# A change to a kernel

A Trainium2 kernel in raw Bass. Each change is traced through the code before it is run; then its result is given, and at the end why.

## The inputs

The reference program's inputs, by name, type and shape:

~~~text
x: float32 [1250, 1024]
src: int32 [41250]
dst: int32 [41250]
edge_weight: float32 [41250]
L0_gnn_bias: float32 [1024]
L0_mix_W_qkv: float32 [1024, 3072]
L0_mix_qn_w: float32 [1024]
L0_mix_kn_w: float32 [1024]
L0_mix_W_out: float32 [1024, 1024]
L0_mix_b_out: float32 [1024]
L0_ffn_norm_scale: float32 [1024]
L0_ffn_gate_w: float32 [1024, 8]
L0_ffn_gate_b: float32 [8]
L0_ffn_mlp1_w: float32 [8, 1024, 512]
L0_ffn_mlp1_b: float32 [8, 512]
L0_ffn_mlp2_w: float32 [8, 256, 1024]
L0_ffn_mlp2_b: float32 [8, 1024]
~~~

## The kernel

This version passes the check below. Parts that the changes do not touch are left out, as marked.

~~~python
from contextlib import ExitStack
import concourse.bass as bass
from concourse import mybir
F32 = mybir.dt.float32
F16 = mybir.dt.float16
I32 = mybir.dt.int32
U32 = mybir.dt.uint32
ALU = mybir.AluOpType
ACT = mybir.ActivationFunctionType
AX = mybir.AxisListType
ENG = mybir.EngineType
P = 128
N, D = 1250, 1024
TT = 125
NT = N // TT
KT = D // P
HEADS = 16
PAIRS = HEADS // 2
AT_UNITS = PAIRS * NT // 2
# ... lines 20 to 27 left out
KV_GROUPS = 4 * (NT - 2)
GROUPS = -(-(CHUNKS + WINDOWS - 1) // G)
STEPS = (GROUPS + 2) * G
Q_GROUPS = GROUPS - KV_GROUPS
# ... lines 32 to 58 left out
def build_gps_layer(nc, x, edges, gnn_bias, w_qkv, qn_w, kn_w, w_flat, b_out,
# ... lines 60 to 64 left out
    with ExitStack() as ctx:
        arena = ctx.enter_context(nc.sbuf_tensor("arena", [P, TOP // 4], F32))
# ... lines 67 to 69 left out
        sem = lambda name: ctx.enter_context(nc.semaphore(name))
# ... lines 71 to 96 left out
        S = Place(S_AT, TOP)
# ... lines 98 to 104 left out
        ks_sum = S([PAIRS]); ks_inv = S([PAIRS])
# ... lines 106 to 121 left out
        kvn = tail([PAIRS, P])
        kvt = tail([2, PAIRS * P], F16)
# ... lines 124 to 143 left out
        w_first = C([3]); w_last = C([3]); ends_i = C([3, 2], I32); n_win = C([3]); first = C([3])
# ... lines 145 to 156 left out
        vt_ = [B([PAIRS, 130], F16) for _ in range(2)]
# ... lines 158 to 227 left out
        kv_zero = sem("kv_zero"); kvn_ready = sem("kvn_ready"); kvt_psum = sem("kvt_psum"); kvt_hi = sem("kvt_hi"); kvt_ready = sem("kvt_ready")
# ... lines 229 to 297 left out
        for n in range(Q_GROUPS):
            Q_AT[divmod((n + 1) * 11 * KT // Q_GROUPS - 1, KT)] = KV_GROUPS + n
# ... lines 300 to 442 left out
            def load_mixed(i):
                h = i % 2
                sp.wait_ge(base_out[h], 32 * (i // 2))
                tile_dma(sp, xm[h], x_rows[i], xm_in[h])
            store_mixed(0)
            load_mixed(2)
            for i in range(2, NT):
                store_mixed(i - 1)
                next_quarters(quarters(i, 0, 1))
                if i + 1 < NT:
                    load_mixed(i + 1)
                next_quarters(quarters(i, 1))
            def load_bias(e, s):
                at = e % 3 * BIAS
                sp.dma_start(bias[:, at:at + 2 * HID], mlp1_b[e * 2 * HID:(e + 1) * 2 * HID].partition_broadcast(P)).then_inc(s, 16)
                sp.dma_start(bias[:, at + 2 * HID:at + BIAS], mlp2_b[e * D:(e + 1) * D].partition_broadcast(P)).then_inc(s, 16)
            sp.wait_ge(mix_mm, 2 * NT)
            load_expert(0, w_slot_in)
            load_bias(0, w_slot_in)
            store_mixed(NT - 1)
            sp.wait_ge(w_slot_in, 128)
            sp.sem_inc(expert_ready, 1)
            for h in range(2):
                sp.wait_ge(base_out[h], 16 * NT)
                sp.wait_ge(t_out[h], 16 * NT)
            sp.wait_ge(spare_in, 16)
            for h in range(2):
                sp.wait_ge(quarter_out[h], 16 * QUARTERS)
            sp.sem_inc(t_whole, 1)
            sp.wait_ge(gate_done, START + NT)
            sp.wait_ge(row_in[1], 16)
            for e in (1, 2):
                if e == 2:
                    sp.wait_ge(prob_mm, 1)
                load_expert(e, w_slot_in)
                load_bias(e, w_slot_in)
                sp.wait_ge(w_slot_in, 128 * (e + 1))
                sp.sem_inc(expert_ready, 1)
            sp.wait_ge(count_in, 1)
            for e in range(3, E):
                done = sp.value_load(base_i[0:1, e - 2:e - 1], min_val=1, max_val=BLOCKS)
                sp.wait_ge(y_ready, START + done)
                load_expert(e, w_slot_in)
                load_bias(e, w_slot_in)
                sp.wait_ge(w_slot_in, 128 * (e + 1))
                sp.sem_inc(expert_ready, 1)
            sp.wait_ge(y_added, 16 * BLOCKS)
        @block.gpsimd
        def _(pool):
            st = Steps(pool, pool_step)
            for s in (at_done,):
                pool.sem_inc(s, START)
            st.done(pool.memset(ident, 0.0))
            pool.affine_select(out=ident, in_=ident, pattern=[[-1, P]], compare_op=ALU.not_equal, fill=1.0,
                               base=0, channel_multiplier=1).then_inc(consts, 1)
            pool.memset(ones, 1.0).then_inc(consts, 1)
            st.done(pool.memset(upper, 1.0))
            pool.affine_select(out=upper, in_=upper, pattern=[[1, P]], compare_op=ALU.is_gt, fill=0.0,
                               base=0, channel_multiplier=-1).then_inc(consts, 1)
            pool.iota(step_iota, [[1, STEPS]], base=0, channel_multiplier=0,
                      allow_small_or_imprecise_dtypes=True).then_inc(consts, 1)
            pool.iota(col_iota, [[1, P], [0, 2]], base=0, channel_multiplier=0,
                      allow_small_or_imprecise_dtypes=True).then_inc(consts, 1)
            pool.memset(zeros, 0.0).then_inc(consts, 1)
            for tile_, v in ((eps_x, EPS_LN / (SX * SX)), (eps_k, EPS_Q * 65536.0), (eps_den, 64e-12 * EPS_Q * SD * SD),
                             (eps_b, EPS_LN), (eps_t, EPS_T / (ST * ST))):
                pool.memset(tile_, v).then_inc(consts, 1)
            pool.wait_ge(consts, 11)
            pool.wait_ge(table_done, 1)
            for k in range(KT):
                pool.memset(w_acc[:, k * D:(k + 1) * D], 0.0).then_inc(acc_zero, 1)
            pool.wait_ge(kv_mm, 4 * NT)
            pool.memset(kvn, 0.0).then_inc(kv_zero, 1)
            pool.wait_ge(kv_used, START + NT)
            pool.wait_ge(piece_done, 2 * EARLY)
            pool.memset(qss, 0.0).then_inc(kv_zero, 1)
            st.done(pool.memset(head_mask, 0.0))
            for a in (0, 64):
                pool.memset(head_mask[a:a + 64, a:a + 64], 1.0).then_inc(kv_zero, 1)
            def query_lo(unit):
# ... lines 523 to 534 stand in the diff
            for j in range(PAIRS):
                attend_lo(j, 0, j)
            pool.wait_ge(mixc_in, 80)
            pool.tensor_tensor(bias_b, bias_b, tm[1], ALU.add).then_inc(mixc_ready, 1)
            pool.wait_ge(mixc_ready, 1)
            def mix_in(i, h, t):
                pool.wait_ge(xm_in[h], 32 * (t + 1))
                pool.tensor_tensor(xm[h][0:TT], xm[h][0:TT], bias_b[0:TT], ALU.add).then_inc(xb_ready, 1)
            def mix_out(i, h):
                pool.wait_ge(t_ready, i + 1)
                pool.tensor_tensor(xm[h][0:TT], xm[h][0:TT], xn2[0:TT], ALU.add).then_inc(base_ready, 1)
            mix_in(0, 0, 0)
            for j in range(4):
                attend_lo(j, 1, PAIRS + j)
            mix_in(1, 1, 0)
            for j in (4, 5):
                attend_lo(j, 1, PAIRS + j)
            mix_out(0, 0)
            for j in (6, 7):
                attend_lo(j, 1, PAIRS + j)
            mix_in(2, 0, 1)
# ... lines 556 to 564 stand in the diff
            pool.iota(e_iota, [[0, NT], [1, E]], base=0, channel_multiplier=0, allow_small_or_imprecise_dtypes=True).then_inc(rank_iota, 1)
            pool.iota(place_iota, [[1, P]], base=0, channel_multiplier=0, allow_small_or_imprecise_dtypes=True).then_inc(rank_iota, 1)
            mix_out(NT - 3, 1)
            mix_out(NT - 2, 0)
            mix_in(NT - 1, 1, NT // 2 - 1)
            mix_out(NT - 1, 1)
            pool.wait_ge(mix_mm, 2 * NT)
            for tile_, pattern, mult in ((b_iota, [[1, BLOCKS]], 0), (token_f, [[TT, NT]], 1), (spare_row, [[1, 1]], 1)):
                pool.iota(tile_, pattern, base=1 if tile_ is token_f else N + 1 if tile_ is spare_row else 0, channel_multiplier=mult,
                          allow_small_or_imprecise_dtypes=True).then_inc(route_iota, 1)
            for e in range(E - 1):
                for c, at in enumerate(([o // 2 for o in slot_off], [0, BIAS, 2 * BIAS])):
                    pool.memset(moves[:, c, e:e + 1], float(at[(e + 1) % 3] - at[e % 3])).then_inc(route_iota, 1)
            pool.wait_ge(tokens_ready, 1)
            pool.wait_ge(t_whole, 1)
            def gather(b, s):
                pool.tensor_copy(row_idx[s], tok_of[:, bass.ds(b, 1)]).then_inc(idx_ready, 1)
                pool.wait_ge(idx_ready, b + 1)
                apart(pool)
                pool.indirect_dma_start(out=rows[s], out_offset=None, in_=t_dram,
                                        in_offset=bass.IndirectOffsetOnAxis(ap=row_idx[s], axis=0)).then_inc(row_in[s], 16)
            def add_block(b, s):
                pool.tensor_copy(to_idx[s], to_of[:, bass.ds(b, 1)]).then_inc(to_ready, 1)
                pool.wait_ge(to_ready, b + 1)
                pool.wait_ge(y_scaled, b + 1)
                if not (isinstance(b, int) and b == 0):
                    pool.wait_ge(y_added, 16 * b)
                apart(pool)
                pool.indirect_dma_start(out=out, out_offset=bass.IndirectOffsetOnAxis(ap=to_idx[s], axis=0), in_=ysb[s], in_offset=None,
                                        compute_op=ALU.add).then_inc(y_added, 16)
            for b in range(4):
                gather(b, b)
            pool.wait_ge(p_ready, 1)
            for b in range(2):
                pool.wait_ge(rt_psum, b + 1)
                gather(b + 4, b)
            for b in range(2, 4):
                pool.wait_ge(rt_psum, b + 1)
                gather(b + 4, b)
                add_block(b - 2, b % 2)
            with pool.Fori(1, (BLOCKS - 7) // 4) as t:
                for h in range(4):
                    pool.wait_ge(rt_psum, 4 * t + h + 1)
                    gather(4 * t + h + 4, h)
                    add_block(4 * t + h - 2, h % 2)
            for b in range((BLOCKS - 7) // 4 * 4, BLOCKS - 4):
                pool.wait_ge(rt_psum, b + 1)
                gather(b + 4, b % 4)
                add_block(b - 2, b % 2)
            for b in range(BLOCKS - 6, BLOCKS):
                add_block(b, b % 2)
            pool.wait_ge(y_added, 16 * BLOCKS)
        @block.tensor
        def _(pe):
            for s in (kv_used, gate_mm):
                pe.sem_inc(s, START)
            pe.wait_ge(consts, 11)
            rows_of = [P, P, LAST_ROWS]
            def first_counts():
                pe.wait_ge(table_step, 1)
                for r in range(3):
                    for q in range(r):
                        pe.matmul(bank[7][:, r:r + 1], ones[0:rows_of[q], :], n_win[0:rows_of[q], q:q + 1], start=(q == 0), stop=False)
                    mm = pe.matmul(bank[7][:, r:r + 1], upper[0:rows_of[r], :], n_win[0:rows_of[r], r:r + 1], start=(r == 0), stop=True)
                mm.then_inc(table_mm, 1)
            def table_column(c, b):
                terms = ((dst8, src_hi), (lo_c,), (ew_hi, ew_lo), (None,))[c]
                for r in range(3):
                    n = rows_of[r]
                    for term in terms:
                        lhs, rhs = (ones16[0:n, :], win_pick) if c == 3 else (term[0:n, r, :], pick)
                        mm = pe.matmul(bank[b][:, 0:STEPS], lhs, rhs[0:n, r, :], start=(r == 0 and term is terms[0]), stop=(r == 2 and term is terms[-1]))
                mm.then_inc(table_mm, 1)
            def xt_half(i, half):
                o = bank[xt_bank(i, half)]
                for k in range(4):
                    mm = pe.transpose(o[:, k * TT:(k + 1) * TT], xs[i % 4][0:TT, (4 * half + k) * P:(4 * half + k + 1) * P], ident[0:TT, 0:TT])
                mm.then_inc(xt_psum, 1)
            def kv_unit(i, b, c0, lower=None):
                for k in range(KT):
# ... lines 645 to 652 left out
            def kv_sums():
                for p in range(PAIRS):
# ... lines 655 to 658 left out
            def step_slots(n):
                _, slot = nc.values_load_multi_w_load_instructions(
                    slot_at[0:1, bass.ds(n * G, G)], engines=(ENG.PE,), min_val=0, max_val=(G - 1) * P,
                    skip_runtime_bounds_check_because="the windows of a group are consecutive")
# ... lines 663 to 739 left out
            def kv_turn():
                pe.wait_ge(kvn_ready, 1)
                for p in range(PAIRS):
# ... lines 743 to 766 left out
            def q_units(t, first=False, last=False):
                for u in range(6):
# ... lines 769 to 782 left out
                    if first and u == 0:
# ... lines 784 to 787 left out
                    if first and u == 2:
# ... lines 789 to 796 left out
            q_units(0, first=True)
# ... lines 798 to 825 left out
            ahead = [(0, 1), (1, 0), (1, 1)]
            for j in range(4, PAIRS + 4):
                attend_unit(j % PAIRS, j // PAIRS, j)
                if j < 10:
                    i, half = ahead[(j - 4) // 2]
                    graph_part(i, (bank[0:2], bank[6:8])[i], half, 4 * (j % 2), 4 * (j % 2) + 4)
            pe.wait_ge(at_done, START + PAIRS)
            for i, half in ((0, 0), (0, 1), (1, 0), (1, 1)):
                attend_unit(4 + 2 * i + half, 1, PAIRS + 4 + 2 * i + half)
                attend_part(0, i, (bank[0:2], bank[6:8])[i], half, 0, 8)
            def mix_tile(i, h, t, attend=True):
                for half in range(2):
                    pe.wait_ge(x1_half, 2 * i - 1 + half)
                    if attend:
                        attend_unit(4 * h + half, t + 1, PAIRS * (t + 1) + 4 * h + half)
                    graph_part(i, bank[0:2], half, 0, KT)
                if h == 0:
                    pe.wait_ge(at_done, START + PAIRS * (t + 1))
                for half in range(2):
                    if attend:
                        j = 4 * h + 2 + half
                        attend_unit(j, t + 1, PAIRS * (t + 1) + j)
# ... lines 848 to 921 left out
            def expert_block(b, s, q, first=False, last=False):
# ... lines 923 to 928 left out
                if not first:
                    act_T(b - 1)
                up(b, s, off, 1)
                if not first:
# ... lines 933 to 935 left out
            expert_block(0, 0, 0, first=True)
# ... lines 937 to 944 left out
        def _(act_e):
# ... lines 946 to 1101 left out
            def query_hi(unit):
                g, j = divmod(unit, PAIRS)
# ... lines 1104 to 1108 left out
            def attend_hi(j, g, unit):
                if unit + 2 < AT_UNITS:
# ... lines 1111 to 1113 left out
            def q_turn(t, first=False, last=False):
                for u in range(6):
# ... lines 1116 to 1119 left out
                    for group in q_groups(6 * t + u):
                        zero_windows(group + 1)
# ... lines 1122 to 1125 left out
                    if first and u == 3:
# ... lines 1127 to 1140 left out
            q_turn(0, first=True)
# ... lines 1142 to 1161 left out
            for j in range(4, PAIRS):
                attend_hi(j, 0, j)
            for j in range(6):
                attend_hi(j, 1, PAIRS + j)
# ... lines 1166 to 1168 left out
            for j in range(6, PAIRS):
                attend_hi(j, 1, PAIRS + j)
            tt_copy(0)
            for i in range(2, NT - 2):
                t, h = divmod(i, 2)
                qs = list(quarters(i))
                attend_hi(4 * h, t + 1, PAIRS * (t + 1) + 4 * h)
                mix_sqrt(i - 1, 1 - h)
                for j in range(1, 4):
                    quarter_split(qs[j - 1])
                    attend_hi(4 * h + j, t + 1, PAIRS * (t + 1) + 4 * h + j)
# ... lines 1180 to 1191 left out
            def row_hi(b, s, first=False):
                a_.wait_ge(rt_psum, b + 1)
                if not first:
# ... lines 1195 to 1208 left out
            row_hi(0, 0, first=True)
            row_hi(1, 1, first=True)
# ... lines 1211 to 1228 left out
        def _(v):
# ... lines 1230 to 1255 left out
            def window_picks():
                v.wait_ge(table_mm, 1)
                st.done(v.tensor_copy(first, bank[7][:, 0:3]))
                v.tensor_tensor(past, first, n_win, ALU.add)
                st.done(v.tensor_tensor(shift, w_first, first, ALU.subtract))
                for r in range(3):
                    st.done(v.tensor_scalar(pick[:, r, :], step_iota, first[:, r:r + 1], None, ALU.is_ge))
# ... lines 1263 to 1309 left out
            def make(n):
                s = n % 2
                cols = lambda a: a[:, n * G:(n + 1) * G].rearrange("p (a j) -> p a j", j=2).unsqueeze(2).to_broadcast([P, G // 2, P, 2])
                key_hot = pairs_of(one_hot[s][:, 1, :])
                v.tensor_tensor(key_hot, columns, cols(key16), ALU.is_equal).then_inc(hot_key, 1)
                v.tensor_tensor(pairs_of(one_hot[s][:, 0, :]), columns, cols(lo16), ALU.is_equal)
                v.wait_ge(hot_key, 2 * n + 1)
                v.tensor_tensor(pairs_of(one_hot[s][:, 2, :]), key_hot, cols(wlo), ALU.mult).then_inc(hot_key, 1)
                v.wait_ge(hot_key, 2 * n + 2)
                v.tensor_tensor(key_hot, key_hot, cols(whi16), ALU.mult).then_inc(hot_ready, 1)
            def accumulate(n):
                s = n % 2
                _, at = nc.values_load_multi_w_load_instructions(
                    base_at[0:1, bass.ds(n, 1)], engines=(ENG.DVE,), min_val=0, max_val=(WINDOWS - G) * P,
                    skip_runtime_bounds_check_because="the table clips the first window of a group to WINDOWS - G")
                v.wait_ge(step_mm, n + 1)
                v.wait_ge(acc_done, START + n)
                v.tensor_tensor(w_acc[:, bass.ds(at[0], G * P)], windows[:, :], w_acc[:, bass.ds(at[0], G * P)], ALU.add).then_inc(acc_done, 1)
            def accumulate_make(n):
                accumulate(n)
                if n + 2 < GROUPS:
                    make(n + 2)
# ... lines 1332 to 1349 left out
            def norm_of_k(i):
# ... lines 1351 to 1353 left out
                st.done(v.tensor_scalar(vt_[0][0:TT, :, P], ones[0:TT, 0:PAIRS], tiny[0:TT, 5:6], None, ALU.mult))
                v.scalar_tensor_tensor(vt_[1][0:TT, :, P], ones[0:TT, 0:PAIRS], tiny[0:TT, 5:6], vt_[0][0:TT, :, P], ALU.mult, ALU.subtract).then_inc(k_rs, 1)
# ... lines 1356 to 1364 left out
            v.wait_ge(knw_in, 16)
            k_weighted(0, 0)
            wkv_part_lo(5)
            k_low(0, 0)
            wkv_part_lo(6)
            k_weighted(0, 1)
            k_sum()
            wkv_part_lo(7)
            for half in range(2):
                xt_lo_half(1, half)
            k_low(0, 1)
            norm_of_k(0)
            for c in range(2):
                v_half(0, c)
            window_counts()
            row_variance(2)
            row_scale(2)
            k_weighted(1, 0)
            k_low(1, 0)
            window_picks()
            row_variance(3)
            hs = halves(1)
            k_weighted(1, 1)
            k_sum()
            piece_lo(hs[0])
            k_low(1, 1)
            norm_of_k(1)
            row_scale(3)
            xt_lo_half(2, 0)
            piece_lo(hs[1])
            read_windows()
            v_half(1, 0)
            for n in hs[2:4]:
                piece_lo(n)
            xt_lo_half(2, 1)
            read_keys()
            make(0)
            v_half(1, 1)
            make(1)
            v.wait_ge(acc_zero, KT)
            for i in range(2, NT):
                n, hs = 4 * (i - 2), halves(i)
                k_weighted(i, 0)
                piece_lo(hs[0])
                k_low(i, 0)
                accumulate(n)
                make(n + 2)
                piece_lo(hs[1])
                k_weighted(i, 1)
                k_sum()
                if i + 2 < NT:
                    row_variance(i + 2)
                accumulate(n + 1)
                k_low(i, 1)
                norm_of_k(i)
                if i + 2 < NT:
                    row_scale(i + 2)
                if i + 1 < NT:
                    xt_lo_half(i + 1, 0)
                piece_lo(hs[2])
                make(n + 3)
                v_half(i, 0)
                accumulate(n + 2)
                if i + 1 < NT:
                    xt_lo_half(i + 1, 1)
                piece_lo(hs[3])
                make(n + 4)
                v_half(i, 1)
                accumulate(n + 3)
                piece_lo(hs[4])
                make(n + 5)
            v.wait_ge(qn_in, 16)
            v.tensor_scalar(qnw, qnw, SD / SW, None, ALU.mult).then_inc(qn_ready, 1)
            def key_sums():
                v.wait_ge(kv_used, START + NT)
                for b in range(3):
                    n = min(3, PAIRS - 3 * b)
                    ins = v.tensor_scalar(ks_sum[:, 3 * b:3 * b + n], bank[3 + b][:, 0:390].rearrange("p (a b) -> p a b", b=130)[:, 0:n, P], 2.0 ** -12, 1e-30,
                                          ALU.mult, ALU.max)
                st.done(ins)
# ... lines 1445 to 1450 stand in the diff
                    for r0 in (0, 64):
                        ins = v.tensor_tensor(kvn[r0:r0 + 64, 3 * b:3 * b + n, r0:r0 + 64],
                                              bank[3 + b][r0:r0 + 64, 0:390].rearrange("p (a b) -> p a b", b=130)[:, 0:n, r0:r0 + 64],
                                              ks_inv[r0:r0 + 64, 3 * b:3 * b + n].unsqueeze(2).to_broadcast([64, n, 64]), ALU.mult)
                ins.then_inc(kvn_ready, 1)
            def kvt_lo():
                for b in range(2):
                    c = slice(4 * b * P, 4 * (b + 1) * P)
                    v.wait_ge(kvt_hi, b + 1)
                    ins = v.tensor_tensor(kvt[:, 1, c], bank[3 + b][:, :], kvt[:, 0, c], ALU.subtract)
                ins.then_inc(kvt_ready, 1)
            def fold_lo(n):
                k, half = divmod(n, 2)
                c = slice(half * 512, half * 512 + 512)
                v.wait_ge(m_hi, n + 1)
                v.scalar_tensor_tensor(wo[:, 1, k, c], bank[fold_bank(n)][:, :], FOLD, wo[:, 0, k, c], ALU.mult, ALU.subtract).then_inc(m_done, 1)
            def acc_part_lo(k):
                v.wait_ge(acc_hi, k + 1)
                v.tensor_tensor(acc_lo_part[k], w_acc[:, k * D:(k + 1) * D], acc_hi_part[:, k, :], ALU.subtract).then_inc(acc_lo, 1)
            def q_unit(t, u):
                g = u % 3
                n = GRP[g][1]
                v.wait_ge(q_sq, 6 * t + u + 1)
                v.wait_ge(q_split, START + 6 * t + u)
                v.tensor_tensor(qss[:, g, 0:n], qss[:, g, 0:n], usq[u % 2][:, 0:n], ALU.add).then_inc(q_split, 1)
            def attend_unit(j, g, unit):
                o, a = bank[unit_bank(unit)], att[j % 2]
                cols = slice(g * AW, (g + 1) * AW)
                if unit == 0:
                    v.wait_ge(eps_ready, 1)
                v.wait_ge(at_mm, unit + 1)
                if unit >= 2:
                    v.wait_ge(at_done, START + unit - 1)
                st.done(v.tensor_tensor(a, o[:, 0:AW], eps_row[:, cols], ALU.add))
                st.done(v.reciprocal(a, a))
                v.scalar_tensor_tensor(a, ut[:, j, cols], SQ, a, ALU.mult, ALU.mult).then_inc(at_f, 1)
# ... lines 1487 to 1497 stand in the diff
                        acc_part_lo(k)
                    if last:
                        for f in folds(u):
                            fold_lo(f)
                        if u >= 4:
                            attend_unit(2 * u - 7, 0, 2 * u - 7)
# ... lines 1504 to 1509 stand in the diff
            q_turn(3, last=True)
            v.wait_ge(eps_ready, 3)
            for j in range(4, PAIRS):
                attend_unit(j, 0, j)
            def add_half(i, h, half):
                c = slice(half * 512, half * 512 + 512)
                o = bank[6 + half] if i == 1 else bank[half]
                v.wait_ge(xb_ready, i + 1)
                v.wait_ge(mix_mm, 2 * i + half + 1)
                v.scalar_tensor_tensor(xm[h][0:TT, c], o[0:TT, :], 1.0 / (SX * SW), xm[h][0:TT, c], ALU.mult, ALU.add).then_inc(x1_half, 1)
            def mix_norm(i, t, h):
                v.wait_ge(x1_half, 2 * i + 2)
                v.bn_stats(ln_st[0:TT, h, 0:6], xm[h][0:TT, 0:512])
                st.done(v.bn_stats(ln_st[0:TT, h, 6:12], xm[h][0:TT, 512:1024]))
                apart(v)
                v.bn_aggr(ln_mv[0:TT, h, :], ln_st[0:TT, h, :]).then_inc(stat2_ready, 1)
                v.wait_ge(sd2_ready, 2 * i + 1)
                st.done(v.reciprocal(ln_rs[0:TT, h, :], ln_sd[0:TT, h, :]))
                v.tensor_scalar(tiny[0:TT, 0:1], ln_mv[0:TT, h, 1:2], ln_rs[0:TT, h, :], ln_rs[0:TT, h, :], ALU.mult, ALU.mult).then_inc(stat2_ready, 1)
                v.wait_ge(base_ready, i)
                v.tensor_scalar(xn2[0:TT], xm[h][0:TT], ln_mv[0:TT, h, 0:1], ln_rs[0:TT, h, :], ALU.subtract, ALU.mult).then_inc(xn2_ready, 1)
                v.wait_ge(sd2_ready, 2 * i + 2)
                st.done(v.reciprocal(tiny[0:TT, 2:3], tiny[0:TT, 1:2]))
                v.wait_ge(t_out[h], 32 * t)
                v.wait_ge(xn2_ready, i + 1)
                v.scalar_tensor_tensor(tm[h][0:TT], xn2[0:TT], tiny[0:TT, 2:3], scale_b[0:TT], ALU.mult, ALU.mult).then_inc(t_ready, 1)
            def tt_lo(i):
                for b in range(2):
                    v.wait_ge(tt_hi, 2 * i + b + 1)
                    v.tensor_tensor(tt[:, KT + 4 * b:KT + 4 * b + 4, :], bank[4 + b][:, 0:4 * TT].rearrange("p (k n) -> p k n", n=TT),
                                    tt[:, 4 * b:4 * b + 4, :], ALU.subtract).then_inc(tt_done, 1)
            def gate(i):
                v.wait_ge(gate_mm, START + i + 1)
                st.done(v.scalar_tensor_tensor(low_logits[0:TT], bank[6 + i % 2][0:TT, E:2 * E], 1.0 / (ST * SW), gate_bias[0:TT], ALU.mult, ALU.add))
                v.scalar_tensor_tensor(logits[0:TT, i, :], bank[6 + i % 2][0:TT, 0:E], 1.0 / (ST * SW), low_logits[0:TT],
                                       ALU.mult, ALU.add).then_inc(gate_done, 1)
            def top_two(a, b):
                v.wait_ge(gate_done, START + b)
                for i in range(a, b):
                    ins = v.max(top_v[0:TT, i, :], logits[0:TT, i, :])
                st.done(ins)
                for i in range(a, b):
                    ins = v.max_index(top_i[0:TT, i, :], top_v[0:TT, i, :], logits[0:TT, i, :])
                st.done(ins)
            def choices(a, b):
                st.done(v.tensor_copy(idx_f[0:TT, a:b], top_i[0:TT, a:b]))
                for c in range(2):
                    ins = v.tensor_tensor(oh[c][0:TT, a:b], e_iota[0:TT, a:b], idx_f[0:TT, a:b, c:c + 1].to_broadcast([TT, b - a, E]), ALU.is_equal)
                st.done(ins)
                ins = v.tensor_tensor(both[0:TT, a:b], oh[0][0:TT, a:b], oh[1][0:TT, a:b], ALU.add)
                for i in range(a, b):
                    st.done(ins)
                    ins = v.tensor_tensor(run[0:TT, i + 1, :], run[0:TT, i, :], both[0:TT, i, :], ALU.add)
                ins.then_inc(route_mm, 1)
            def places(a, b):
                for c in range(2):
                    ins = v.tensor_tensor(cum_hot[c][0:TT, a:b], oh[c][0:TT, a:b], bank[2][0:TT, a * E:b * E].rearrange("p (a b) -> p a b", b=E), ALU.mult)
                st.done(ins)
                for c in range(2):
                    ins = v.tensor_reduce(slot_f[0:TT, c, a:b], cum_hot[c][0:TT, a:b], AX.X, ALU.add)
                st.done(ins)
                st.done(v.tensor_copy(slot_i[0:TT, :, a:b], slot_f[0:TT, :, a:b]))
                v.tensor_scalar(slot_p[0:TT, 0, :, a:b], slot_i[0:TT, :, a:b], P - 1, None, ALU.bitwise_and)
                st.done(v.tensor_scalar(slot_p[0:TT, 1, :, a:b], slot_i[0:TT, :, a:b], 7, None, ALU.logical_shift_right))
                for q in range(2):
                    ins = v.tensor_copy(slot_pf[0:TT, q, :, a:b], slot_p[0:TT, q, :, a:b])
                st.done(ins)
                for c in range(2):
                    ins = v.tensor_tensor(place_hot[0:TT, c * NT + a:c * NT + b], place_iota[0:TT].unsqueeze(1).to_broadcast([TT, b - a, P]),
                                          slot_pf[0:TT, 0, c, a:b].unsqueeze(2).to_broadcast([TT, b - a, P]), ALU.is_equal)
                return ins
            def quarter_split(q):
                v.wait_ge(quarter_hi, q + 1)
                v.scalar_tensor_tensor(quarter_part[q % 2][:, 1, :], quarter[q % 2], SW, quarter_part[q % 2][:, 0, :], ALU.mult, ALU.subtract).then_inc(quarter_lo, 1)
            for j in range(2):
                attend_unit(j, 1, PAIRS + j)
            for half in range(2):
                attend_unit(2 + half, 1, PAIRS + 2 + half)
            for half in range(2):
                attend_unit(4 + half, 1, PAIRS + 4 + half)
                add_half(0, 0, half)
            mix_norm(0, 0, 0)
            for half in range(2):
                attend_unit(6 + half, 1, PAIRS + 6 + half)
                add_half(1, 1, half)
            v.wait_ge(gate_hi, 1)
            v.scalar_tensor_tensor(gate16[:, :, E:2 * E], gate_f.rearrange("p (k e) -> p k e", e=E), SW, gate16[:, :, 0:E], ALU.mult, ALU.subtract).then_inc(gate_lo, 1)
            for i in range(2, NT - 2):
                t, h = divmod(i, 2)
                unit = PAIRS * (t + 1) + 4 * h
                qs = list(quarters(i))
                attend_unit(4 * h, t + 1, unit)
                mix_norm(i - 1, (i - 1) // 2, 1 - h)
                attend_unit(4 * h + 1, t + 1, unit + 1)
                tt_lo(i - 2)
                if i > 2:
                    gate(i - 3)
                    top_two(i - 3, i - 2)
                quarter_split(qs[0])
                quarter_split(qs[1])
                attend_unit(4 * h + 2, t + 1, unit + 2)
                add_half(i, h, 0)
                quarter_split(qs[2])
                attend_unit(4 * h + 3, t + 1, unit + 3)
                add_half(i, h, 1)
                for q in qs[3:]:
                    quarter_split(q)
            for i in range(NT - 2, NT):
                mix_norm(i - 1, (i - 1) // 2, 1 - i % 2)
                tt_lo(i - 2)
                gate(i - 3)
                top_two(i - 3, i - 2)
                for q in quarters(i, 0, 3):
                    quarter_split(q)
                if i == NT - 1:
                    v.wait_ge(rank_iota, 2)
                    st.done(v.memset(run[:, 0, :], 0.0))
                    choices(0, FIRST_RANKS)
                add_half(i, i % 2, 0)
                for q in quarters(i, 3, 4):
                    quarter_split(q)
                add_half(i, i % 2, 1)
                for q in quarters(i, 4):
                    quarter_split(q)
            mix_norm(NT - 1, NT // 2 - 1, 1)
            tt_lo(NT - 2)
            gate(NT - 3)
# ... lines 1637 to 1647 stand in the diff
            v.tensor_tensor(pe_[0:TT], top_v[0:TT, :, 1], top_v[0:TT, :, 0], ALU.subtract).then_inc(route_exp, 1)
            v.wait_ge(rank_mm, 2)
            st.done(v.tensor_scalar(cnt_i, bank[1][:, 0:E], float(P - 1), None, ALU.add))
            st.done(v.tensor_scalar(cnt_i, cnt_i, 7, None, ALU.logical_shift_right))
            st.done(v.tensor_scalar(nblk, cnt_i, 1.0, None, ALU.max))
            st.done(v.tensor_tensor(steps_of, upto, nblk.unsqueeze(1).to_broadcast([P, E + 1, E]), ALU.mult))
            st.done(v.tensor_reduce(cum, steps_of, AX.X, ALU.add))
            v.wait_ge(rank_mm, 3)
            places(FIRST_RANKS, NT)
            for c in range(2):
                ins = v.tensor_tensor(cum_hot[c][0:TT], oh[c][0:TT], cum[0:TT, 0:E].unsqueeze(1).to_broadcast([TT, NT, E]), ALU.mult)
            st.done(ins)
            for c in range(2):
                ins = v.tensor_reduce(cum_of[0:TT, c * NT:(c + 1) * NT], cum_hot[c][0:TT], AX.X, ALU.add)
            st.done(ins)
            st.done(v.tensor_tensor(block_f[0:TT], cum_of[0:TT], slot_pf[0:TT, 1].rearrange("p a b -> p (a b)"), ALU.add))
            st.done(v.tensor_tensor(block_hot[0:TT], b_iota[0:TT].unsqueeze(1).to_broadcast([TT, 2 * NT, BLOCKS]),
                                    block_f[0:TT].unsqueeze(2).to_broadcast([TT, 2 * NT, BLOCKS]), ALU.is_equal))
            for c in range(2):
                ins = v.tensor_tensor(block_token[0:TT, c * NT:(c + 1) * NT], block_hot[0:TT, c * NT:(c + 1) * NT],
                                      token_f[0:TT].unsqueeze(2).to_broadcast([TT, NT, BLOCKS]), ALU.mult)
            ins.then_inc(slots_ready, 1)
            v.tensor_copy(base_i, cum)
            v.memset(offf[:, 1, :], 0.0)
            v.memset(offf[:, 0, :], float(slot_off[0] // 2))
            st.done(v.tensor_tensor(ge, b_iota.unsqueeze(2).to_broadcast([P, BLOCKS, E - 1]),
                                    cum[:, 1:E].unsqueeze(1).to_broadcast([P, BLOCKS, E - 1]), ALU.is_ge))
            st.done(v.tensor_reduce(expf, ge, AX.X, ALU.add))
            v.wait_ge(token_mm, 1)
            v.tensor_scalar(tok_of, bank[4][:, 0:BLOCKS], -1.0, 0.0, ALU.add, ALU.max).then_inc(tokens_ready, 1)
            st.done(v.tensor_copy(tok_f, bank[4][:, 0:BLOCKS]))
            st.done(v.tensor_scalar(empty, tok_f, 0.5, spare_row, ALU.is_lt, ALU.mult))
            v.scalar_tensor_tensor(to_of, tok_f, -1.0, empty, ALU.add, ALU.add)
            for c, to in enumerate((blk_i, bias_i)):
                st.done(v.tensor_tensor(moved, ge, moves[:, c:c + 1, :].to_broadcast([P, BLOCKS, E - 1]), ALU.mult))
                st.done(v.tensor_reduce(expf2, moved, AX.X, ALU.add))
                v.tensor_tensor(to, expf2, offf[:, c, :], ALU.add)
            st.done(v.tensor_copy(exp_i, expf))
            v.sem_inc(count_in, 1)
            v.wait_ge(pexp_in, 1)
            st.done(v.tensor_scalar(pden[0:TT], pe_[0:TT], 1.0, None, ALU.add))
            st.done(v.reciprocal(prob[0:TT, 0, :], pden[0:TT]))
            st.done(v.tensor_tensor(prob[0:TT, 1, :], pe_[0:TT], prob[0:TT, 0, :], ALU.mult))
            st.done(v.tensor_copy(p_hl[0:TT, 0, :], flat(prob[0:TT])))
            st.done(v.tensor_tensor(p_hl[0:TT, 1, :], flat(prob[0:TT]), p_hl[0:TT, 0, :], ALU.subtract))
            for c in range(2):
                ins = v.tensor_tensor(block_p[0:TT, c], block_hot[0:TT], p_hl[0:TT, c, :].unsqueeze(2).to_broadcast([TT, 2 * NT, BLOCKS]), ALU.mult)
            ins.then_inc(probs_ready, 1)
            v.wait_ge(prob_mm, 1)
            st.done(v.tensor_copy(p_of, bank[1][:, 0:BLOCKS]))
            v.sem_inc(p_ready, 1)
            def row_lo(b, s):
                for q in range(2):
                    v.wait_ge(rt_hi, 2 * b + q + 1)
                    ins = v.tensor_tensor(rowT[s][:, 1, 4 * q:4 * q + 4, :], bank[2 + 2 * s + q][:, :].rearrange("p (k n) -> p k n", n=P),
                                          rowT[s][:, 0, 4 * q:4 * q + 4, :], ALU.subtract)
                ins.then_inc(rt_done, 1)
            def swiglu(b):
                at = v.value_load(bias_i[0:1, bass.ds(b, 1)], min_val=0, max_val=2 * BIAS)
                v.wait_ge(h_mm, b + 1)
                v.scalar_tensor_tensor(hb, bank[6][:, :], 1.0 / (ST * SW), bias[:, bass.ds(at, 2 * HID)], ALU.mult, ALU.add).then_inc(h_evac, 1)
                v.wait_ge(h_evac, b + 1)
                pairs = hb.rearrange("p (j c) -> p j c", c=2)
                v.tensor_scalar(glu, pairs[:, :, 0], 7.0, None, ALU.min).then_inc(glu_ready, 1)
                st.done(v.tensor_scalar(lin, pairs[:, :, 1], -7.0, 7.0, ALU.max, ALU.min))
                st.done(v.scalar_tensor_tensor(lin, lin, 1.0, glu, ALU.add, ALU.mult))
                v.wait_ge(sg_ready, b + 1)
                v.wait_ge(at_psum, b)
                v.scalar_tensor_tensor(act, lin, SX, sg, ALU.mult, ALU.mult).then_inc(act_ready, 1)
            def act_lo(b):
                v.wait_ge(a_hi, b + 1)
                v.tensor_tensor(actT[:, 1, :, :], bank[7][:, 0:2 * P].rearrange("p (k n) -> p k n", n=P), actT[:, 0, :, :], ALU.subtract).then_inc(a_done, 1)
            def evac_y(b, s):
                at = v.value_load(bias_i[0:1, bass.ds(b, 1)], min_val=0, max_val=2 * BIAS)
                v.wait_ge(y_mm, b + 1)
                if not (isinstance(b, int) and b < 2):
                    v.wait_ge(y_added, 16 * (b - 1))
                for half in range(2):
                    ins = v.scalar_tensor_tensor(ysb[s][:, half * 512:half * 512 + 512], bank[half][:, :], 1.0 / (SX * SW),
                                                 bias[:, bass.ds(at + 2 * HID + half * 512, 512)], ALU.mult, ALU.add)
# ... lines 1728 to 1789 left out
~~~

## The check

Each version is built for the chip and then run in the instruction-level simulator with its race detector on. The run must end, and the outputs must be finite and agree with the reference within bounds. A version can fail by a data race, a semaphore race, a deadlock, NaN or inf, wrong values, a read of memory that it has not written, or a refusal by the build. The simulator fills memory that was never written with NaN and refuses most reads of bytes that still belong to an earlier tile. The race detector takes semaphore waits and drains, with what follows from them, as order. Queue order serves between TensorE's matmuls and transposes, except in the row-tile case below; on another engine it does not order a compute instruction's write after an earlier compute instruction's read, whatever the distance. It also counts as data races, when nothing orders them, two engines on one PSUM bank and 32-partition quadrant, reads included; two matmuls from different row tiles of one tiling mode into one bank and quadrant; and two Pool instructions in which different Q7 cores both read or both write the same 16 partitions, the cores being counted from each operand's start partition. A wait on an engine's compute instruction covers its earlier compute instructions. Most reads of SBUF or PSUM bytes last written under another tensor's name are refused, padding included.

## Change 1, to the kernel above

~~~diff
--- before.py
+++ after.py
@@ -523,12 +523,12 @@
                 g, j = divmod(unit, PAIRS)
                 pool.wait_ge(den_hi, unit + 1)
                 pool.tensor_tensor(q_lo[unit % 2], ut[:, j, g * AW:(g + 1) * AW], q_hi[unit % 2], ALU.subtract).then_inc(den_lo, 1)
-            def attend_lo(j, g, unit):
+            def attend_lo(j, g, unit, ahead=2):
                 if unit == 0:
                     for early in range(2):
                         query_lo(early)
-                if unit + 2 < AT_UNITS:
-                    query_lo(unit + 2)
+                if ahead and unit + ahead < AT_UNITS:
+                    query_lo(unit + ahead)
                 pool.wait_ge(at_hi, unit + 1)
                 pool.tensor_tensor(ut16[:, j, bass.ds(2 * g + 1, 1), :].rearrange("p o n -> p (o n)"), att[j % 2],
                                    ut16[:, j, bass.ds(2 * g, 1), :].rearrange("p o n -> p (o n)"), ALU.subtract).then_inc(at_done, 1)
@@ -556,9 +556,13 @@
             for t in range(1, NT // 2 - 1):
                 for h in range(2):
                     i = 2 * t + h
-                    attend_lo(4 * h, t + 1, PAIRS * (t + 1) + 4 * h)
+                    unit = PAIRS * (t + 1) + 4 * h
+                    attend_lo(4 * h, t + 1, unit)
+                    if unit + 3 < AT_UNITS:
+                        query_lo(unit + 3)
                     mix_out(i - 1, 1 - h)
-                    for j in range(4 * h + 1, 4 * h + 4):
+                    attend_lo(4 * h + 1, t + 1, unit + 1, ahead=0)
+                    for j in range(4 * h + 2, 4 * h + 4):
                         attend_lo(j, t + 1, PAIRS * (t + 1) + j)
                     mix_in(i + 1, 1 - h, (i + 1) // 2)
             pool.wait_ge(m_mm, 2 * KT)
@@ -1445,6 +1449,7 @@
                 st.done(v.reciprocal(ks_inv, ks_sum))
                 v.tensor_tensor(ks_sum, ks_sum, qnw, ALU.mult).then_inc(qk_ready, 1)
                 st.done(v.tensor_scalar(ks_inv, ks_inv, SKV * 2.0 ** -12, None, ALU.mult))
+            def key_values():
                 v.wait_ge(kv_zero, 4)
                 for b in range(3):
                     n = min(3, PAIRS - 3 * b)
@@ -1487,11 +1492,17 @@
             def q_turn(t, first=False, last=False):
                 for u in range(6):
                     for group in q_groups(6 * t + u):
-                        if group > KV_GROUPS:
+                        if group == KV_GROUPS + 2:
+                            accumulate(group)
+                            key_values()
+                            make(group + 2)
+                        elif group > KV_GROUPS + 2:
                             accumulate_make(group)
                     if last and u >= 4:
                         attend_unit(2 * u - 8, 0, 2 * u - 8)
                     q_unit(t, u)
+                    if first and u == 0:
+                        make(KV_GROUPS + 3)
                     if first and u == 3:
                         kvt_lo()
                     for k in splits(6 * t + u):
@@ -1504,6 +1515,8 @@
             accumulate(KV_GROUPS)
             key_sums()
             make(KV_GROUPS + 2)
+            accumulate(KV_GROUPS + 1)
+            v.wait_ge(kv_zero, 2)
             q_turn(0, first=True)
             q_turn(1)
             q_turn(2)
@@ -1637,11 +1650,11 @@
             v.wait_ge(rank_mm, 1)
             v.wait_ge(mix_mm, 2 * NT)
             places(0, FIRST_RANKS)
+            tt_lo(NT - 1)
             gate(NT - 2)
             top_two(NT - 3, NT - 1)
             v.wait_ge(route_iota, 3 + 2 * (E - 1))
             st.done(v.tensor_tensor(upto, b_iota[:, 0:E + 1].unsqueeze(2).to_broadcast([P, E + 1, E]), e_iota[:, 0:1, :].to_broadcast([P, E + 1, E]), ALU.is_gt))
-            tt_lo(NT - 1)
             gate(NT - 1)
             top_two(NT - 1, NT)
             choices(FIRST_RANKS, NT)
~~~

### Trace

1. The diff, hunk by hunk.
 - Pool `attend_lo`: new `ahead=2`; a 0 skips the `query_lo` call (`q_lo`, `den_hi`, `den_lo`).
 - Pool tile loop: `query_lo(unit + 3)` moves in front of `mix_out(i - 1, 1 - h)`; `attend_lo(4h+1)` uses `ahead=0`.
 - Vector `key_sums` is split; the `kvn` part becomes `key_values`, with `wait_ge(kv_zero, 4)`.
 - Vector `q_turn`: group `KV_GROUPS + 2` runs `accumulate`, `key_values`, `make`; `make(KV_GROUPS + 3)` follows the first `q_unit`.
 - Vector, before `q_turn(0)`: `accumulate(KV_GROUPS + 1)` and `wait_ge(kv_zero, 2)`.
 - Vector tail: `tt_lo(NT - 1)` goes before `gate(NT - 2)`.

2. Does every unit still get one `query_lo`, in order? AT_UNITS = 8*10//2 = 40. First trip, t=1, h=0: unit 16; `attend_lo(0)` issues query 18, the new line issues 19, unit 17 issues none, units 18 and 19 issue 20 and 21. Middle, t=2, h=1: unit 28, queries 30, 31, none, 32, 33. Last, t=3, h=1: unit 36, queries 38 and 39, then 40 and 41 fail `< AT_UNITS`. The `den_lo` sequence is unchanged.

3. Can the earlier `query_lo(unit + 3)` overwrite `q_lo[(unit+1) % 2]` while TensorE reads it for unit+1? The passing code issued the same call after `attend_lo(unit)` and `mix_out`, before the wait `at_hi >= unit+2`. `mix_out` waits on `t_ready`, which says nothing about unit+1's matmul. The other queries issue at the same relative point: `query_lo(unit+2)` precedes the wait for unit's own `at_hi`. So the protection must come through `wait_ge(den_hi, unit + 1)` in `query_lo`; `query_hi`'s waits are left out. The new call keeps that wait at value unit+4, so the order it carries is retained.

4. Can Pool now block forever in front of `mix_out(i - 1)`? It waits for ScalarE's `query_hi(unit+3)`, called in `attend_hi(4h+1)`, after `mix_sqrt(i-1)` and `quarter_split(qs[0])`. The former needs `stat2_ready` from `mix_norm(i-1)`. With m = i-1, its first two increments come before `wait_ge(base_ready, m)`, and that value m is reached by `mix_out(i-2)`, already issued. For i=2 it needs `base_ready >= 1`, from `mix_out(0, 0)` before the loop. No path there runs through `mix_out(i-1)`.

5. The other leg is `quarter_split(qs[0])`. SP runs `store_mixed(i - 1)`, which plausibly waits for `mix_out(i-1)`, then `next_quarters(quarters(i, 0, 1))`. If that call loads `qs[0]` itself, a cycle arises: Pool on ScalarE, ScalarE on SP, SP on Pool. If, as the name and the two-slot `quarter[q % 2]` suggest, it refills two quarters ahead, `qs[0]` and `qs[1]` were loaded during tile i-1 and there is no cycle. The body is left out, so this remains a residual risk rather than a finding.

6. TensorE's unit+1, on which the query may depend, follows `wait_ge(x1_half, 2 * i - 1 + half)`. At half=1 this is 2i, reached by `add_half(i-1, ...)` in the previous Vector trip. Nothing there needs `mix_out(i-1)`.

7. `kv_zero` increments: `kvn` memset 1, `qss` memset 2, the two `head_mask` memsets 3 and 4, all from Pool in that order. `wait_ge(kv_zero, 2)` therefore covers `qss` before `q_unit(0, 0)` reads it; `wait_ge(kv_zero, 4)` still covers `kvn` in `key_values`. `ks_inv` is closed by `st.done` before the split. `qk_ready` is still incremented in `key_sums`.

8. Group order, with KV_GROUPS = 4*8 = 32. The last loop trip is i=9, n=28, ending in `make(33)`. Then come `accumulate(32)`, `make(34)`, `accumulate(33)`. `make(35)` follows `q_unit(0, 0)`; it overwrites `one_hot[1]`, used by group 33, whose `step_mm >= 34` was awaited in `accumulate(33)`. `accumulate(34)` then precedes `make(36)`, which overwrites `one_hot[0]`. The `hot_key` waits 2n+1 and 2n+2 stay in sequence provided group 34 comes at u >= 1; at u=0, `make(36)` would precede `make(35)`. Q_GROUPS is left out. The placement is `(n + 1) * 11 * KT // Q_GROUPS - 1`: n=2 gives 264 // Q_GROUPS - 1, so row 1 or later needs Q_GROUPS at most 29.

9. Does `accumulate(33)` before `q_turn` wait on something behind Vector? It needs TensorE's group 33 and ScalarE's `zero_windows(33)`, issued with group 32 in `q_turn`; `accumulate(32)` already waits before `q_turn` on a group placed inside `q_units(0)`. The first accesses of `qss` and `usq` have no preceding Vector `q_unit` to wait for, and double-buffered `usq[u % 2]` gives two units of slack.

10. Does delaying `kvn_ready` close a cycle? `kv_turn` waits for it; `kvt_lo` runs at u=3. TensorE's `first and u == 2` block fits `kv_turn`, and the unit's own lines stand before that block. With group 34 at u at most 2, its matmuls would precede `kv_turn`, and Vector reaches `key_values` before `kvt_lo`. The block bodies are left out; a cycle would need `kv_turn` in the u=0 block. Banks 3 to 5 must keep the sums until `kvn_ready`, and `kv_turn` waits on it before its matmuls.

11. Tail: does `tt_lo(9)` overwrite low `tt` while TensorE reads it for gate 8? The loops already issue `tt_lo(i - 2)` before `gate(i - 3)`, so there `gate` is not its guard; `tt_hi` is the wait carried along (2*9+b+1 = 19, 20). `mix_norm(9)` is already issued, so the transposes can proceed. `low_logits`: `gate(9)` writes it after `top_two(7, 9)` waits `gate_done >= START + 9`, which covers `gate(8)`'s read; for `gate(8)`, the `st.done` waits in `places` cover `gate(7)`. The Trainium skill's Vector engine page says consecutive Vector operations need a semaphore for read-after-write; these reads have `st.done` or `gate_done`.

12. Weighing: no printed line yields a certain fault. A hang is the chief alternative, through steps 5, 8 or 10. The riskiest new access is the `kvn` write from banks 3 to 5 during the first query turn; `kv_zero >= 4` closes its zeroing and `kvn_ready` its reuse in `kv_turn`. The forecast is a pass.

Verdict before the run: it passes the check (chance of passing: 73 in 100).

### Result

The version passed the check.

## Why change 1 passed

A near version failed with a data race:

~~~text
RaceCondition: Single-core race (core 0)
READ(arena) without proper synchronization with prior op WRITE(arena) which is Pool instruction #28, but this READ is only synchronized with Pool instructions through #26.
Prior Instruction I-823 :  PL Memset wait:S[piece_done]>=44 out=[dt.float32@arena_set+48824:[[53200, 128], [1, 1254]]] mode=Const constant=0  update:S[kv_zero]++1
Current Instruction I-12187 : DVE TensorTensor wait:S[q_split]>=1 out=[dt.float32@arena_set+48824:[[53200, 128], [1, 418]]] in=[dt.float32@arena_set+48824:[[53200, 128], [1, 418]], dt.float32@arena_set+47976:[[53200, 128], [1, 418]]] op=AluOpType.add  update:S[q_split]++1
~~~

From that version to this one:

~~~diff
--- before.py
+++ after.py
@@ -1517,4 +1517,5 @@
             make(KV_GROUPS + 2)
             accumulate(KV_GROUPS + 1)
+            v.wait_ge(kv_zero, 2)
             q_turn(0, first=True)
             q_turn(1)
~~~

The easiest break is the first `q_unit(0, 0)`. It reads and writes `qss`, which Pool zeroes with `pool.memset(qss, 0.0).then_inc(kv_zero, 1)`, the second `kv_zero` increment after the one for `kvn`.

Before the change, `key_sums` ran whole ahead of `q_turn(0, first=True)`, and its `v.wait_ge(kv_zero, 4)` covered that memset as well as `kvn` and `head_mask`. The split moves this wait into `key_values`, which runs only with group `KV_GROUPS + 2` inside `q_turn`. The added `v.wait_ge(kv_zero, 2)` restores the order for `qss`; the wait for 4 still stands before `key_values` writes `kvn`.

The near version lacks only that added line. Its message names a Pool Memset, instruction #28, that updates `kv_zero`, against a DVE TensorTensor add waiting on `q_split` at 1. Both cover `arena_set+48824`: 1254 columns written, 418 read. That is the `qss` memset and the add of `q_unit`; Vector was ordered with Pool only through #26.

The rule is in the check and the message: an access on another engine needs a semaphore wait that covers the earlier write.

On a chip. No chip run of this version is shown, and a pass in the simulator leaves that open.

The trace in hindsight. The forecast was right. Step 7 decided it: the count of `kv_zero` increments, and 2 covering `qss`. Steps 3, 5, 8 and 10 rested on left-out lines: `query_hi`, SP's `next_quarters`, the value of Q_GROUPS and the blocks of TensorE's `q_units`. Step 5 also guessed from a name. Step 9 leaned on the order of calls in part-printed `q_turn` code. The pass settles, for the simulator, the doubts about a hang in steps 5, 8 and 10 and about `q_lo` reuse in step 3; none was shown from the code.

To carry over. When a block holding a semaphore wait is moved later, list every buffer whose first use relied on that wait, and check that each use left in front is still ordered after its own writer's write, by a wait or a drain or what follows from them.
